# Causal self-attention followed by a top-two mixture-of-experts feed-forward layer

A Trainium2 kernel in raw Bass, and a series of changes to it. Each change is traced through the code, then its result is given.

The kernel runs as three blocks in which each engine has its own instruction stream and only explicit semaphores order one engine against another. In the first block the engines walk one shared `plan` of items covering weight preparation, attention over 128-row tiles, the second normalisation, routing, and scattering of rows to per-expert regions of `xs` in DRAM. The second block loops over 256-row expert tiles, loads rows and weights into two alternating buffer sets, runs the two-layer expert network and scatters the results to `yk`. The third block loads the two expert rows of each token into the `yt` ring, weighs and adds them, applies `W_out` and adds `xall`. Large products are formed by `mm3` from a high and a low part of each operand, and counting semaphores such as `misc_done`, `moe_done` and `res_done` guard reused buffers and PSUM banks.

## The inputs

The reference program's inputs, by name, type and shape:

~~~text
L0_attn_x: float32 [1, 4096, 256]
L0_attn_Qw: float32 [256, 256]
L0_attn_Kw: float32 [256, 256]
L0_attn_Vw: float32 [256, 256]
L0_ffn_W_in: float32 [256, 256]
L0_ffn_b_in: float32 [256]
L0_ffn_W_gate: float32 [256, 8]
L0_ffn_b_gate: float32 [8]
L0_ffn_W1: float32 [8, 256, 1024]
L0_ffn_b1: float32 [8, 1024]
L0_ffn_W2: float32 [8, 1024, 256]
L0_ffn_b2: float32 [8, 256]
L0_ffn_W_out: float32 [256, 256]
L0_ffn_b_out: float32 [256]
~~~

## The kernel

This version passes the check below. Parts that the changes do not touch are left out, as marked.

~~~python
from contextlib import ExitStack
import concourse.bass as bass
from concourse import mybir
F32 = mybir.dt.float32
F32R = mybir.dt.float32r
BF16 = mybir.dt.bfloat16
I32 = mybir.dt.int32
U32 = mybir.dt.uint32
ALU = mybir.AluOpType
ACT = mybir.ActivationFunctionType
AX = mybir.AxisListType
P = 128
EPS = 1e-5
NEG = -3.0e38
RSQRT_SEED = 0x5F3759DF
def rows_bcast(dram, n):
    return dram.rearrange("(a n) -> a n", a=1).partition_broadcast(n).rearrange("p a n -> p (a n)")
def mm3(pe, out, w, m, start, stop):
    pe.matmul(out, w[0], m[0], start=start, stop=False)
    pe.matmul(out, w[0], m[1], start=False, stop=False)
    return pe.matmul(out, w[1], m[0], start=False, stop=stop)
def make_plan(NT):
    NH = NT // 2
# ... lines 24 to 26 left out
    groups = [[g(h) for g in group] for h in range(NH) for group in (
        [lambda h: ("ln2", h, 0)],
        [lambda h: ("ln2", h, 1)],
        [lambda h: ("ln2", h, 2)],
        [lambda h: ("fT", h)],
        [lambda h: ("t", h, 0), lambda h: ("t", h, 1)],
        [lambda h: ("route", h, 0), lambda h: ("route", h, 1), lambda h: ("route", h, 2)],
        [lambda h: ("pre", h)],
        [lambda h: ("place", h, 0), lambda h: ("place", h, 1), lambda h: ("place", h, 2)])]
    fins, loads, last_fT = 0, 0, -1
    def ffn_group():
        nonlocal loads, last_fT
        out = []
        if groups and (groups[0][0][0] != "ln2" or groups[0][0][1] < loads):
            out = groups.pop(0)
            if out[0][0] == "fT":
                last_fT = out[0][1]
        if loads < NH and 2 * loads + 1 < fins and loads - 1 <= last_fT:
            out = out + [("ld2", loads)]
            loads += 1
        return out
# ... lines 48 to 50 left out
    while next_b < NT or groups or finished:
# ... lines 52 to 79 left out
        for n, (j, c) in enumerate(slots):
            if scores:
                plan.append(scores.pop(0))
            plan.append(("tp", j, c))
            if exps:
                plan.append(exps.pop(0))
            if last_pv:
                plan.append(last_pv)
            last_pv = ("pv", j, c)
            upto = (n + 1) * len(ahead) // len(slots)
            plan += ahead[placed:upto] + ffn_group()
            placed = upto
        plan += ahead[placed:] + scores + exps
        if not slots:
            plan += ffn_group()
        plan += late[:1]
        late = late[1:]
        s += 1
    return plan
def build_kernel(nc, x_in, Qw, Kw, Vw, W_in, b_in, W_gate, b_gate, W1, b1, W2, b2, W_out, b_out, out):
    S, D = x_in.shape[1], x_in.shape[2]
    E, F = W1.shape[0], W1.shape[2]
    K2 = 2
    NT = S // P
    NH = NT // 2
    DC = D // P
    CH = 4 * P
    NCH = S // CH
    HC = F // P
    TS = 2 * P
    REGION = S + TS
    NTILES = (K2 * S + E * (TS - 1)) // TS
    ROW = D + 1
    NOWHERE = 1.0e6
    SCALE = 1.0 / float(D) ** 0.5
    NS = 10
    GW = D + E
# ... lines 117 to 119 left out
    xs = nc.dram_tensor("routed_rows", [E * REGION + TS, ROW], F32).ap()
    yk = nc.dram_tensor("expert_rows", [K2 * S, D], F32).ap()
    x2d = nc.dram_tensor("x_after_attention", [S, D], F32).ap()
# ... lines 123 to 126 left out
    KINDS = ("wT", "M", "G", "xT", "qm", "v", "fT", "t", "pre")
    HILO = ("M", "xT", "qm", "v", "fT")
# ... lines 129 to 137 left out
    with ExitStack() as keep:
        def sbk(name, shape, dt):
            return keep.enter_context(nc.sbuf_tensor(name, shape, dt))
        def sem(name):
            return keep.enter_context(nc.semaphore(name))
# ... lines 143 to 152 left out
        in_w2 = [sem(f"in_w2{p}") for p in range(2)]
        def keep_warm(pe, bank, n):
            for _ in range(n):
                pe.matmul(bank[:, 0:P], ident[:], ident[:], start=True, stop=True)
        with ExitStack() as ctx:
            def sb(name, shape, dt):
                return ctx.enter_context(nc.sbuf_tensor(name, shape, dt))
            ps_s = [ctx.enter_context(nc.psum_tensor(f"ps_s{k}", [P, CH], F32)) for k in range(2)]
            ps_t = [ctx.enter_context(nc.psum_tensor(f"ps_t{k}", [P, CH], F32)) for k in range(2)]
            ps_o = [ctx.enter_context(nc.psum_tensor(f"ps_o{k}", [P, CH], F32)) for k in range(2)]
            ps_m = [ctx.enter_context(nc.psum_tensor(f"ps_m{k}", [P, CH], F32)) for k in range(2)]
            xT = [sb(f"xT{k}", [P, DC, S], F32R) for k in "hl"]
            V = [sb(f"V{k}", [P, NT, D], F32R) for k in "hl"]
            QT = [[sb(f"QT{p}{k}", [P, DC, 2 * P], F32R) for k in "hl"] for p in range(2)]
            PT = [[sb(f"PT{p}{k}", [P, CH], F32R) for k in "hl"] for p in range(2)]
# ... lines 168 to 215 left out
            tabj = sb("tabj", [1, E, E], F32)
            base255 = sb("base255", [P, E], F32)
            tabi = sb("tabi", [1, E], I32)
            f32 = lambda ap: ap.bitcast(F32)
            wraw = [scores[:, NS - 1 - k, :].rearrange("p (c n) -> p c n", c=DC) for k in (3, 2, 0, 4)]
            wTr = [scores[:, NS - 1 - k, :].rearrange("p (c n) -> p c n", c=DC) for k in (5, 6, 1)]
            bin_wide = scores[:, NS - 3, 0:DC * P].rearrange("p (c n) -> p c n", c=DC)
            flat = scores[0:1, :, :].rearrange("p s n -> p (s n)")
            oneh = flat[:, 0:2 * NTILES * E].rearrange("p (k t e) -> p k t e", k=2, e=E)
            tabf = flat[:, 2 * NTILES * E:2 * NTILES * E + 4 * NTILES].rearrange("p (k t) -> p k t", k=4)
            assert 2 * NTILES * E + 4 * NTILES <= (NS - 8) * CH
            w_in = sem("w_in")
            attn_w_in = sem("attn_w_in")
            x_ld = [sem(f"x_ld{p}") for p in range(2)]
            res_ld = [sem(f"res_ld{p}") for p in range(2)]
            consts = sem("consts")
            vchain = sem("vchain")
            pchain = sem("pchain")
            var_ready = [sem(f"var_ready{k}") for k in (1, 2)]
# ... lines 235 to 265 left out
            N_W = 6
            pad2 = pad[:].unsqueeze(1).to_broadcast([P, 2, ROW])
            def padding(eng, e):
                r = eng.snap(eng.value_load(pad_row[0:1, e:e + 1], min_val=0, max_val=E * REGION - TS))
                eng.dma_start(xs[bass.ds(r, TS), :].rearrange("(p a) d -> p a d", a=2), pad2).then_inc(padded, 16)
            @block.sync
            def _(sp):
                def load_x(h):
                    sp.dma_start(xn[h % 2][:], x[h * 2 * P:(h + 1) * 2 * P, :].rearrange(
                        "(t p) d -> p t d", p=P)).then_inc(x_ld[h % 2], 16)
                load_x(0)
                for k, w in enumerate((Qw, Kw, W_in, Vw)):
                    sp.dma_start(wraw[k], w.rearrange("(c p) n -> p c n", p=P)).then_inc(
                        w_in if k == 2 else attn_w_in, 16)
                sp.dma_start(wg[:], W_gate.rearrange("(c p) n -> p c n", p=P)).then_inc(w_in, 16)
                sp.dma_start(bin_row[:], rows_bcast(b_in, P)).then_inc(w_in, 16)
                sp.dma_start(bgate[:], rows_bcast(b_gate, P)).then_inc(w_in, 16)
                for c in range(DC):
                    sp.dma_start(bin_col[:, c:c + 1],
                                 b_in[c * P:(c + 1) * P].rearrange("(p a) -> p a", a=1)).then_inc(w_in, 16)
                for h in range(1, 2):
                    load_x(h)
# ... lines 288 to 308 left out
                sp.wait_ge(pt_full, chunk0[NT])
                sp.dma_start(w1r0, W1[0].rearrange("(c p) n -> p c n", p=P)).then_inc(in_w1[0], 16)
                sp.dma_start(w2r0, W2[0].rearrange("(p c) n -> p c n", c=HC)).then_inc(in_w2[0], 16)
                sp.dma_start(xs[E * REGION:E * REGION + TS, :].rearrange("(p a) d -> p a d", a=2),
                             pad2).then_inc(padded, 16)
                sp.wait_ge(counted, 1)
                for e in range(E // 2):
                    padding(sp, e)
                for p in range(2):
                    sp.wait_ge(x2_stored[p], 16 * NH)
                sp.wait_ge(padded, 16 * (E + 1))
            @block.gpsimd
            def _(pool):
                done = [0]
                def link(ins):
                    done[0] += 1
                    ins.then_inc(pchain, 1)
                    pool.wait_ge(pchain, done[0])
                link(pool.memset(ident[:], 0.0))
                pool.affine_select(out=ident[:], in_=ident[:], compare_op=ALU.not_equal, fill=1.0, base=0,
                                   pattern=[[-1, P]], channel_multiplier=1).then_inc(consts, 1)
                link(pool.memset(causal[:], 0.0))
                pool.affine_select(out=causal[:, CH - P:], in_=causal[:, CH - P:], compare_op=ALU.is_ge, fill=NEG,
                                   base=0, pattern=[[-1, P]], channel_multiplier=1).then_inc(consts, 1)
                link(pool.memset(before[:], 0.0))
                pool.affine_select(out=before[:], in_=before[:], compare_op=ALU.is_ge, fill=1.0, base=0,
                                   pattern=[[-1, P]], channel_multiplier=1).then_inc(consts, 1)
                pool.memset(ones[:], 1.0).then_inc(consts, 1)
                link(pool.memset(earlier[:], 0.0))
                pool.affine_select(out=earlier[:], in_=earlier[:], compare_op=ALU.is_ge, fill=1.0, base=0,
                                   pattern=[[-1, E], [1, E]], channel_multiplier=0).then_inc(consts, 1)
                pool.iota(target_i[:], pattern=[[2 * P, NT], [1, K2]], base=0,
                          channel_multiplier=2).then_inc(consts, 1)
                pool.iota(base_i[:], pattern=[[REGION, E]], base=0, channel_multiplier=0).then_inc(consts, 1)
                pool.iota(tau_i[:], pattern=[[1, NTILES]], base=0, channel_multiplier=0).then_inc(consts, 1)
                link(pool.memset(pad[:], 0.0))
                pool.memset(pad[:, D:ROW], NOWHERE).then_inc(consts, 1)
                for it in plan:
                    if it[0] == "route" and it[2] == 0:
                        h = it[1]
                        pool.wait_ge(misc_done, job[("t", h, 1)] + 1)
                        for s in range(2):
                            pool.tensor_copy(trow[:, s, 1, 0:D], trow[:, s, 0, 0:D]).then_inc(t_ready, 1)
                        pool.wait_ge(wdone, 1)
                        pool.tensor_copy(trow[:, :, :, D], target[:, 2 * h:2 * h + 2, :]).then_inc(t_ready, 1)
                    elif it[0] == "place" and it[2] == 1:
                        h = it[1]
                        pool.wait_ge(slots_ready, h + 1)
                        pool.wait_ge(t_ready, 3 * (h + 1))
                        for s in range(2):
                            for k in range(K2):
                                pool.indirect_dma_start(
                                    xs, bass.IndirectOffsetOnAxis(ap=slot[:, 2 * h + s, k:k + 1], axis=0),
                                    trow[:, s, k, :], None, bounds_check=E * REGION - 1).then_inc(scattered, 16)
                pool.wait_ge(scattered, 16 * 2 * K2 * NH)
            @block.scalar
            def _(act):
                act.preload_act_table_set("natural_log_exp_and_others")
                def hi(it, dst):
                    act.wait_ge(misc_full, job[it] + 1)
                    w = dst.free_size()
                    src = ps_m[job[it] % 2][:, 0:w]
                    if len(dst.shape) == 3:
                        src = src.rearrange("p (c n) -> p c n", c=dst.shape[1])
                    nc.scalar.copy(dst, src).then_inc(misc_hi, 1)
                for it in plan:
                    if it[0] == "Vw":
                        act.wait_ge(attn_w_in, 16 * 3)
                        nc.scalar.copy(Vws[0][:], wraw[3]).then_inc(wcast, 1)
                    elif it[0] == "Wi":
                        act.wait_ge(w_in, 16 * N_W)
                        nc.scalar.copy(Wi[0][:, :, 0:D], wraw[2]).then_inc(wcast, 1)
                    elif it[0] == "M":
                        hi(it, Mw[0][:])
                    elif it[0] == "xT":
                        hi(it, xT[0][:, :, it[1] * 2 * P:(it[1] + 1) * 2 * P])
                    elif it[0] == "qm":
                        hi(it, QT[it[1] % 2][0][:])
                    elif it[0] == "v":
# ... lines 388 to 390 left out
                    elif it[0] == "ex":
                        _, i, c = it
                        g = chunk0[i] + c
                        w, _w = width(i, c)
                        act.wait_ge(max_ready, i + 1)
                        p = scores[:, g % NS, 0:w]
                        nc.scalar.activation(p, p, ACT.Exp, bias=negm[:, i:i + 1], scale=SCALE,
                                             accum_out=lsum[:, i, c:c + 1]).then_inc(exp_done, 1)
                    elif it[0] == "tp":
                        _, i, c = it
                        g = chunk0[i] + c
                        w, _w = width(i, c)
                        act.wait_ge(pt_full, g + 1)
                        if g >= 2:
                            act.wait_ge(pv_done, g - 1)
                        nc.scalar.copy(PT[g % 2][0][:, 0:w], ps_t[g % 2][:, 0:w]).then_inc(pt_hi, 1)
                    elif it[0] in ("ln1", "ln2") and it[2] == 1:
                        k = int(it[0] == "ln2")
                        act.wait_ge(var_ready[k], it[1] + 1)
                        nc.scalar.activation(nw[k][:, 1, :], nw[k][:, 0, :], ACT.Ln).then_inc(log_done[k], 1)
                        act.wait_ge(log_done[k], it[1] + 1)
                        nc.scalar.activation(nw[k][:, 2, :], nw[k][:, 1, :], ACT.Exp,
                                             scale=-0.5).then_inc(rstd_guess[k], 1)
                    elif it[0] == "route" and it[2] == 2:
                        act.wait_ge(gate_diff, it[1] + 1)
                        nc.scalar.activation(ge[:], gd[:], ACT.Exp).then_inc(gate_exp, 1)
                act.wait_ge(counted, 1)
                for e in range(E // 2, E):
                    padding(nc.scalar, e)
            @block.tensor
            def _(pe):
                def bank(it):
                    n = job[it]
                    if n >= 2:
                        pe.wait_ge(misc_done, n - 1)
                    return ps_m[n % 2]
                pe.wait_ge(consts, 1)
                keep_warm(pe, ps_o[0], 16)
                pe.wait_ge(consts, 9)
                for it in plan:
                    kind = it[0]
                    if kind == "wT":
                        if it[1] == 0:
                            pe.wait_ge(attn_w_in, 16 * 3)
                        elif it[1] == 2:
                            pe.wait_ge(w_in, 16 * N_W)
                        ps = bank(it)
                        for ce in range(DC):
                            for cd in range(DC):
                                at = ce * D + cd * P
                                last = pe.transpose(ps[:, at:at + P], wraw[it[1]][:, cd, ce * P:(ce + 1) * P],
                                                    ident[:])
                        last.then_inc(misc_full, 1)
                    elif kind == "M":
                        pe.wait_ge(misc_done, job[("wT", 1)] + 1)
                        ps = bank(it)
                        for cd in range(DC):
                            for ce in range(DC):
                                last = pe.matmul(ps[:, cd * D:(cd + 1) * D], wTr[0][:, ce, cd * P:(cd + 1) * P],
                                                 wTr[1][:, ce, :], start=(ce == 0), stop=(ce == DC - 1))
                        last.then_inc(misc_full, 1)
                    elif kind == "G":
                        pe.wait_ge(misc_done, job[("wT", 2)] + 1)
                        ps = bank(it)
                        pe.wait_ge(wdone, 3)
                        for cd in range(DC + 1):
                            for ce in range(DC):
                                w = wTr[2][:, ce, cd * P:(cd + 1) * P] if cd < DC else bin_wide[:, ce, :]
                                last = pe.matmul(ps[:, cd * E:(cd + 1) * E], w, wg[:, ce, :],
                                                 start=(ce == 0), stop=(ce == DC - 1))
                        last.then_inc(misc_full, 1)
# ... lines 462 to 481 left out
                                           [m[:, c1, c2 * P:(c2 + 1) * P] for m in Mw],
                                           [t[:, c1, h * 2 * P:(h + 1) * 2 * P] for t in xT],
                                           c1 == 0, c1 == DC - 1)
                        last.then_inc(misc_full, 1)
                    elif kind == "v":
                        h = it[1]
                        pe.wait_ge(vw_lo, 1)
                        ps = bank(it)
                        for s in range(2):
                            for c in range(DC):
                                at = (2 * h + s) * P
                                last = mm3(pe, ps[:, s * D:(s + 1) * D], [t[:, c, at:at + P] for t in xT],
                                           [w[:, c, :] for w in Vws], c == 0, c == DC - 1)
                        last.then_inc(misc_full, 1)
                    elif kind == "t":
                        _, h, s = it
                        pe.wait_ge(misc_done, job[("fT", h)] + 1)
                        pe.wait_ge(wdone, 5)
                        ps = bank(it)
                        for c in range(DC):
# ... lines 502 to 543 left out
                                pe.wait_ge(fin_done, i - 1)
                        for k in range(w // P):
                            kt = c * 4 + k
                            last = mm3(pe, ps_o[i % 2][:, 0:D], [p[:, k * P:(k + 1) * P] for p in PT[g % 2]],
                                       [v[:, kt, :] for v in V], kt == 0, kt == i)
                        last.then_inc(pv_done, 1)
            @block.vector
            def _(dve):
                done = [0]
                def link(ins):
                    done[0] += 1
                    ins.then_inc(vchain, 1)
                    dve.wait_ge(vchain, done[0])
# ... lines 557 to 575 left out
                def lo(it, dst, hi_part):
                    dve.wait_ge(misc_hi, hijob[it] + 1)
                    src = ps_m[job[it] % 2][:, 0:dst.free_size()].rearrange("p (c n) -> p c n", c=dst.shape[1])
                    dve.tensor_tensor(dst, src, f32(hi_part), ALU.subtract).then_inc(misc_done, 1)
                dve.wait_ge(consts, 9)
                dve.tensor_copy(target[:], target_i[:]).then_inc(wdone, 1)
                dve.tensor_copy(tau[:], tau_i[:])
                dve.tensor_scalar(base255[:], base_i[:], -float(TS - 1), None, ALU.add)
                dve.tensor_copy(base[:], base_i[:]).then_inc(wdone, 1)
                dve.wait_ge(wdone, 2)
                link(dve.tensor_copy(cnt[:], base[:]))
                for it in plan:
                    kind = it[0]
                    if kind == "Vw":
                        dve.wait_ge(wcast, 1)
                        dve.tensor_tensor(Vws[1][:], wraw[3], f32(Vws[0][:]), ALU.subtract).then_inc(vw_lo, 1)
                    elif kind == "Wi":
                        dve.wait_ge(w_in, 16 * N_W)
                        for c in range(DC):
                            last = dve.tensor_copy(bin_wide[:, c, :], bin_col[:, c:c + 1].to_broadcast([P, P]))
                        last.then_inc(wdone, 1)
                        dve.wait_ge(wcast, 2)
                        dve.tensor_tensor(Wi[1][:, :, 0:D], wraw[2], f32(Wi[0][:, :, 0:D]),
                                          ALU.subtract).then_inc(wdone, 1)
                    elif kind == "wT":
                        dve.wait_ge(misc_full, job[it] + 1)
# ... lines 602 to 605 left out
                    elif kind == "G":
# ... lines 607 to 610 left out
                        dve.tensor_tensor(Wi[1][:, :, D:GW], g2, f32(Wi[0][:, :, D:GW]),
                                          ALU.subtract).then_inc(wdone, 1)
                        dve.tensor_tensor(gate_bias[:], ps[:, DC * E:(DC + 1) * E], bgate[:],
                                          ALU.add).then_inc(misc_done, 1)
# ... lines 615 to 641 left out
                    elif kind == "qk":
# ... lines 643 to 646 left out
                        if g >= NS:
                            dve.wait_ge(pt_full, g - NS + 1)
                        diag = c == i // 4
                        mask = causal[:, CH - w:] if diag else causal[:, 0:1].to_broadcast([P, w])
# ... lines 651 to 755 left out
        XG = 8
# ... lines 757 to 763 left out
        with ExitStack() as ctx:
            def sb(name, shape, dt):
                return ctx.enter_context(nc.sbuf_tensor(name, shape, dt))
            ps_x = ctx.enter_context(nc.psum_tensor("ps_x", [P, CH], F32))
            NHB = 3
            ps_h = [ctx.enter_context(nc.psum_tensor(f"ps_h{k}", [P, CH], F32)) for k in range(NHB)]
            ps_e = [[ctx.enter_context(nc.psum_tensor(f"ps_e{p}{s}", [P, CH], F32)) for s in range(2)]
                    for p in range(2)]
            HQ = HC // 2
# ... lines 773 to 814 left out
            def _(sp):
                def load(t, p, head):
                    r = sp.snap(sp.value_load(tile_row[0:1, bass.ds(t, 1)], min_val=0, max_val=E * REGION))
                    e = sp.snap(sp.value_load(tile_expert[0:1, bass.ds(t, 1)], min_val=0, max_val=E - 1))
                    if not head:
                        done = sp.snap(t - 1)
                        q1 = sp.snap(DC * (t - 1))
                        q2 = sp.snap(HQ * (t - 1))
                        sp.wait_ge(xt_full, done)
                        sp.wait_ge(idx_done, done)
                    sp.dma_start(xr[p][:], xs[bass.ds(r, TS), :].rearrange("(a q) d -> q a d", q=P))\
                      .then_inc(in_x[p], 16)
                    if not head:
                        sp.wait_ge(w1_lo, q1)
                    sp.dma_start(w1r[p], W1[bass.ds(e, 1), :, :].rearrange("a (c q) n -> q (a c) n", q=P))\
                      .then_inc(in_w1[p], 16)
                    if not head:
                        sp.wait_ge(w2_lo, q2)
                    sp.dma_start(w2r[p], W2[bass.ds(e, 1), :, :].rearrange("a (q c) n -> q (a c) n", c=HC))\
                      .then_inc(in_w2[p], 16)
                    if not head:
                        sp.wait_ge(e_out, done)
                    sp.dma_start(b1s[p][:], b1[bass.ds(e, 1), :].rearrange("a (q c) -> q (a c)", c=HC))\
                      .then_inc(in_b[p], 16)
                    sp.dma_start(b2s[p][:], b2[bass.ds(e, 1), :].partition_broadcast(P).rearrange(
                        "q a n -> q (a n)")).then_inc(in_b[p], 16)
                sp.dma_start(xr[0][:], xs[0:TS, :].rearrange("(a q) d -> q a d", q=P)).then_inc(in_x[0], 16)
                sp.dma_start(b1s[0][:], b1[0].rearrange("(q c) -> q c", c=HC)).then_inc(in_b[0], 16)
                sp.dma_start(b2s[0][:], rows_bcast(b2[0], P)).then_inc(in_b[0], 16)
                load(1, 1, True)
                over_tiles(sp, lambda t, p: load(t, p, False), 2)
                sp.dma_start(wor[:], W_out.rearrange("(c p) n -> p c n", p=P)).then_inc(wo_in, 16)
                sp.dma_start(bo[:], rows_bcast(b_out, P)).then_inc(wo_in, 16)
                for g in range(NT // XG):
                    sp.dma_start(xall[:, g * XG:(g + 1) * XG, :], x2d[g * XG * P:(g + 1) * XG * P, :].rearrange(
                        "(t p) d -> p t d", p=P)).then_inc(xall_in, 16)
            @block.gpsimd
            def _(pool):
                def store(t, p, head):
                    if not head:
                        pool.wait_ge(e_stored[p], 32 * half(t))
                    pool.wait_ge(in_x[p], 16 * (half(t) + 1))
                    pool.tensor_copy(eidx[p][:], xr[p][:, :, D]).then_inc(idx_done, 1)
                    pool.wait_ge(idx_done, t + 1)
                    pool.wait_ge(e_out, t + 1)
                    for s in range(2):
                        pool.indirect_dma_start(
                            yk, bass.IndirectOffsetOnAxis(ap=eidx[p][:, s:s + 1], axis=0), esb[p][:, s, :], None,
                            bounds_check=K2 * S - 1, oob_is_err=False).then_inc(e_stored[p], 16)
                for t in range(NTILES):
                    store(t, t % 2, t < 2)
                for p in range(2):
                    pool.wait_ge(e_stored[p], 32 * ((NTILES - p + 1) // 2))
            @block.scalar
            def _(act):
                def split_w1(t, p, c):
                    if c == 0:
                        act.wait_ge(in_w1[p], 16 * (half(t) + 1))
                    nc.scalar.copy(w1[p][0][:, c].rearrange("q h m -> q m h"),
                                   w1r[p][:, c, :].rearrange("q (m h) -> q m h", h=HC)).then_inc(w1_hi, 1)
                def split_w2(t, p, q):
                    if q == 0:
                        act.wait_ge(in_w2[p], 16 * (half(t) + 1))
                    nc.scalar.copy(w2[p][0][:, 2 * q:2 * q + 2, :], w2r[p][:, 2 * q:2 * q + 2, :]).then_inc(w2_hi, 1)
                def rows_hi(t):
                    act.wait_ge(xt_full, t + 1)
                    nc.scalar.copy(xrT[0][:], ps_x[:].rearrange("q (c n) -> q c n", c=DC)).then_inc(xt_hi, 1)
                def tile(t, p, last):
                    for q in range(HQ):
                        if q == 0:
                            act.wait_ge(in_b[p], 32 * (half(t) + 1))
                        act.wait_ge(hid_full, t * HQ + (q + 1))
                        for k in range(2):
                            h = 2 * q + k
                            r = nc.scalar.activation(mid[:, h, :], ps_h[q % 2][:, k * TS:(k + 1) * TS], ACT.Relu,
                                                     bias=b1s[p][:, h:h + 1])
                        r.then_inc(relu_done, 1)
                        if not last and q < DC:
                            split_w1(t + 1, 1 - p, q)
                    if not last:
                        rows_hi(t + 1)
                        for q in range(HQ):
                            split_w2(t + 1, 1 - p, q)
                for c in range(DC):
                    split_w1(0, 0, c)
                rows_hi(0)
                for q in range(HQ):
                    split_w2(0, 0, q)
                n = (NTILES - 1) // 2
                with act.Fori(0, n) as j:
                    for k in range(2):
                        tile(j * 2 + k, k, False)
                for t in range(2 * n, NTILES):
                    tile(t, t % 2, t == NTILES - 1)
                act.wait_ge(wo_in, 32)
                nc.scalar.copy(wo[0][:], wor[:]).then_inc(wo_hi, 1)
            @block.tensor
            def _(pe):
# ... lines 913 to 921 left out
                def tile(t, p, first, head, last_tile):
                    for q in range(HQ):
                        if not first:
                            pe.wait_ge(relu_done, t * HQ + (q - 1))
                        elif q >= 2:
                            pe.wait_ge(relu_done, q - 1)
                        if q == 0:
                            pe.wait_ge(xt_lo, t + 1)
                            pe.wait_ge(w1_lo, DC * (t + 1))
                        for k in range(2):
                            h = 2 * q + k
                            for c in range(DC):
                                last = mm3(pe, ps_h[q % 2][:, k * TS:(k + 1) * TS], [w[:, c, h, :] for w in w1[p]],
                                           [x_[:, c, :] for x_ in xrT], c == 0, c == DC - 1)
                        last.then_inc(hid_full, 1)
                    if not last_tile:
                        rows(t + 1, 1 - p, False)
                    for q in range(HQ):
                        pe.wait_ge(mid_lo, t * HQ + (q + 1))
                        if q == 0:
                            pe.wait_ge(w2_lo, HQ * (t + 1))
                            if not head:
                                pe.wait_ge(e_out, t - 1)
                        for h in (2 * q, 2 * q + 1):
                            for s in range(2):
                                last = mm3(pe, ps_e[p][s][:, 0:D], [m[:, h, s * P:(s + 1) * P] for m in midT],
                                           [w[:, h, :] for w in w2[p]], h == 0, h == HC - 1)
                    last.then_inc(e_full, 1)
                keep_warm(pe, ps_e[0][0], 24)
                rows(0, 0, True)
                tile(0, 0, True, True, False)
                tile(1, 1, False, True, False)
                n = (NTILES - 3) // 2
                with pe.Fori(0, n) as j:
                    for k in range(2):
                        tile(j * 2 + (k + 2), k, False, False, False)
                for t in range(2 + 2 * n, NTILES):
                    tile(t, t % 2, False, False, t == NTILES - 1)
            @block.vector
            def _(dve):
                def split_w1(t, p, c):
                    dve.wait_ge(w1_hi, DC * t + (c + 1))
                    dve.tensor_tensor(w1[p][1][:, c].rearrange("q h m -> q m h"),
                                      w1r[p][:, c, :].rearrange("q (m h) -> q m h", h=HC),
                                      f32(w1[p][0][:, c]).rearrange("q h m -> q m h"),
# ... lines 967 to 976 left out
                def tile(t, p, head, last):
                    for q in range(HQ):
                        at = slice(2 * q, 2 * q + 2)
                        dve.wait_ge(relu_done, t * HQ + (q + 1))
                        dve.tensor_copy(midT[0][:, at, :], mid[:, at, :]).then_inc(mid_hi, 1)
                        dve.wait_ge(mid_hi, t * HQ + (q + 1))
                        dve.tensor_tensor(midT[1][:, at, :], mid[:, at, :], f32(midT[0][:, at, :]),
                                          ALU.subtract).then_inc(mid_lo, 1)
                        if not last and q < DC:
                            split_w1(t + 1, 1 - p, q)
                    if not last:
                        rows_lo(t + 1)
                        for q in range(HQ):
                            split_w2(t + 1, 1 - p, q)
                    if not head:
                        dve.wait_ge(e_stored[p], 32 * half(t))
                    dve.wait_ge(e_full, t + 1)
                    for s in range(2):
                        r = dve.tensor_tensor(esb[p][:, s, :], ps_e[p][s][:, 0:D], b2s[p][:], ALU.add)
                    r.then_inc(e_out, 1)
# ... lines 997 to 1006 left out
                        tile(j * 2 + (k + 2), k, False, False)
                for t in range(2 + 2 * n, NTILES):
                    tile(t, t % 2, False, t == NTILES - 1)
        with ExitStack() as ctx:
            def sb(name, shape, dt):
                return ctx.enter_context(nc.sbuf_tensor(name, shape, dt))
            NB, NR = 6, 3
            ps_c = [ctx.enter_context(nc.psum_tensor(f"ps_c{k}", [P, CH], F32)) for k in range(NR)]
            ps_y = [ctx.enter_context(nc.psum_tensor(f"ps_y{k}", [P, CH], F32)) for k in range(NR)]
            yt = [sb(f"yt{p}", [P, 2, K2, D], F32) for p in range(NB)]
            part = [sb(f"part{p}", [P, 2, D], F32) for p in range(NR)]
            moe = [sb(f"moe{p}", [P, 2, D], F32) for p in range(NR)]
            moeT = [[sb(f"moeT{p}{k}", [P, DC, 2, P], F32R) for k in "hl"] for p in range(NR)]
# ... lines 1020 to 1031 left out
            stored = [sem(f"stored{p}") for p in range(NR)]
            block = ctx.enter_context(nc.Block())
            def rows_of(dram, h):
                return dram[h * 2 * P:(h + 1) * 2 * P, :].rearrange("(t p) d -> p t d", p=P)
            @block.sync
            def _(sp):
                def load(h):
                    if h >= NB:
                        sp.wait_ge(moe_done, h - NB + 1)
                    sp.dma_start(yt[h % NB][:].rearrange("p t k d -> p t (k d)"),
                                 yk[h * 4 * P:(h + 1) * 4 * P, :].rearrange(
                                     "(t p k) d -> p t (k d)", p=P, k=K2)).then_inc(y_in[h % NB], 16)
                for h in range(NB):
                    load(h)
                for k in range(NH):
                    if k + NB < NH + 2 and k >= 2:
                        load(k + NB - 2)
                    sp.wait_ge(res_done, k + 1)
                    sp.dma_start(rows_of(y_out, k), res[k % NR][:]).then_inc(stored[k % NR], 16)
                for p in range(NR):
                    sp.wait_ge(stored[p], 16 * ((NH - p + NR - 1) // NR))
            @block.gpsimd
            def _(pool):
                pool.wait_ge(wo_in, 32)
                pool.wait_ge(xall_in, 16 * (NT // XG))
                for h in range(NH):
                    xt = xall[:, 2 * h:2 * h + 2, :]
                    pool.tensor_tensor(xt, xt,
                                       bo[:].unsqueeze(1).to_broadcast([P, 2, D]), ALU.add).then_inc(xb_done, 1)
            @block.scalar
            def _(act):
                def weigh(h):
                    act.wait_ge(y_in[h % NB], 16 * (h // NB + 1))
                    if h >= NR:
                        act.wait_ge(moe_done, h - NR + 1)
                    for t in range(2):
                        last = nc.scalar.activation(part[h % NR][:, t, :], yt[h % NB][:, t, 0, :], ACT.Copy,
                                                    scale=route_w[:, 2 * h + t, 0:1])
                    last.then_inc(part_done, 1)
                weigh(0)
                weigh(1)
                for h in range(NH):
                    if h + 2 < NH:
                        weigh(h + 2)
                    act.wait_ge(mt_full, h + 1)
                    if h >= NR:
                        act.wait_ge(y_full, h - NR + 1)
                    nc.scalar.copy(moeT[h % NR][0][:].rearrange("p c t m -> p (c t m)"),
                                   ps_c[h % NR][:]).then_inc(mt_hi, 1)
            @block.tensor
            def _(pe):
                keep_warm(pe, ps_c[0], 24)
                for h in range(NH + 1):
                    if h < NH:
                        pe.wait_ge(moe_done, h + 1)
                        if h >= NR:
                            pe.wait_ge(mt_lo, h - NR + 1)
                        for c in range(DC):
                            for t in range(2):
                                at = (c * 2 + t) * P
                                last = pe.transpose(ps_c[h % NR][:, at:at + P], moe[h % NR][:, t, c * P:(c + 1) * P],
                                                    ident[:])
                        last.then_inc(mt_full, 1)
                    if h >= 1:
                        k = h - 1
                        pe.wait_ge(mt_lo, k + 1)
                        if k == 0:
                            pe.wait_ge(wo_lo, 1)
                        if k >= NR:
                            pe.wait_ge(res_done, k - NR + 1)
                        for t in range(2):
                            for c in range(DC):
                                last = mm3(pe, ps_y[k % NR][:, t * D:(t + 1) * D],
                                           [m[:, c, t, :] for m in moeT[k % NR]],
                                           [w[:, c, :] for w in wo], c == 0, c == DC - 1)
                        last.then_inc(y_full, 1)
            @block.vector
            def _(dve):
                def weigh(h):
                    b = h % NB
                    if h >= NR:
                        dve.wait_ge(mt_full, h - NR + 1)
                    dve.wait_ge(part_done, h + 1)
                    for t in range(2):
                        last = dve.scalar_tensor_tensor(moe[h % NR][:, t, :], yt[b][:, t, 1, :],
                                                        route_w[:, 2 * h + t, 1:2], part[h % NR][:, t, :],
                                                        ALU.mult, ALU.add)
                    last.then_inc(moe_done, 1)
                dve.wait_ge(wo_hi, 1)
                dve.tensor_tensor(wo[1][:], wor[:], f32(wo[0][:]), ALU.subtract).then_inc(wo_lo, 1)
                weigh(0)
                for h in range(NH + 1):
                    if h + 1 < NH:
                        weigh(h + 1)
                    if h < NH:
                        dve.wait_ge(mt_hi, h + 1)
                        dve.tensor_tensor(moeT[h % NR][1][:].rearrange("p c t m -> p (c t m)"), ps_c[h % NR][:],
                                          f32(moeT[h % NR][0][:]).rearrange("p c t m -> p (c t m)"),
                                          ALU.subtract).then_inc(mt_lo, 1)
                    if h >= 1:
                        k = h - 1
                        dve.wait_ge(y_full, k + 1)
                        dve.wait_ge(xb_done, k + 1)
                        if k >= NR:
                            dve.wait_ge(stored[k % NR], 16 * (k // NR))
                        dve.tensor_tensor(res[k % NR][:].rearrange("p t d -> p (t d)"), ps_y[k % NR][:],
                                          xall[:, 2 * k:2 * k + 2, :].rearrange("p t d -> p (t d)"),
                                          ALU.add).then_inc(res_done, 1)
_INS = ['L0_attn_x', 'L0_attn_Qw', 'L0_attn_Kw', 'L0_attn_Vw', 'L0_ffn_W_in', 'L0_ffn_b_in', 'L0_ffn_W_gate',
        'L0_ffn_b_gate', 'L0_ffn_W1', 'L0_ffn_b1', 'L0_ffn_W2', 'L0_ffn_b2', 'L0_ffn_W_out', 'L0_ffn_b_out']
_OUTS = [((1, 4096, 256), 'float32')]
def kernel(**inputs):
# ... lines 1144 to 1149 left out
    for name in _INS:
        a = _np.ascontiguousarray(inputs[name])
        arrays[f"in_{name}_dram"] = a
        args.append(nc.dram_tensor(f"in_{name}_dram", a.shape, _mybir.dt.from_np(a.dtype), kind="ExternalInput").ap())
    for i, (shape, dtype) in enumerate(_OUTS):
        dt = _mybir.dt.from_np(_np.dtype(dtype))
        args.append(nc.dram_tensor(f"out_{i}_dram", shape, dt, kind="ExternalOutput").ap())
# ... lines 1157 to 1161 left out
~~~

## The check

Each version is built for the chip and then run in the instruction-level simulator with its race detector on. The run must end, and the outputs must be finite and agree with the reference within bounds. A version can fail by a data race (a PSUM bank conflict among them), a semaphore race, a deadlock, NaN or inf, wrong values, a read of memory that it has not written, or a refusal by the build. The simulator fills memory that was never written with NaN and refuses most reads of bytes that still belong to an earlier tile.

## Change 1, to the kernel above

This one passes the check and is taken as given; a later change starts from it.

~~~diff
--- before.py
+++ after.py
@@ -30,8 +30,8 @@
         [lambda h: ("ln2", h, 2)],
         [lambda h: ("fT", h)],
         [lambda h: ("t", h, 0), lambda h: ("t", h, 1)],
-        [lambda h: ("route", h, 0), lambda h: ("route", h, 1), lambda h: ("route", h, 2)],
-        [lambda h: ("pre", h)],
+        [lambda h: ("route", h, 0)], [lambda h: ("route", h, 1)],
+        [lambda h: ("route", h, 2), lambda h: ("pre", h)],
         [lambda h: ("place", h, 0), lambda h: ("place", h, 1), lambda h: ("place", h, 2)])]
     fins, loads, last_fT = 0, 0, -1
     def ffn_group():
@@ -83,11 +83,12 @@
             plan.append(("tp", j, c))
             if exps:
                 plan.append(exps.pop(0))
+            upto = (n + 1) * len(ahead) // len(slots)
+            plan += ahead[placed:upto]
             if last_pv:
                 plan.append(last_pv)
             last_pv = ("pv", j, c)
-            upto = (n + 1) * len(ahead) // len(slots)
-            plan += ahead[placed:upto] + ffn_group()
+            plan += ffn_group()
             placed = upto
         plan += ahead[placed:] + scores + exps
         if not slots:
@@ -225,7 +226,8 @@
             tabf = flat[:, 2 * NTILES * E:2 * NTILES * E + 4 * NTILES].rearrange("p (k t) -> p k t", k=4)
             assert 2 * NTILES * E + 4 * NTILES <= (NS - 8) * CH
             w_in = sem("w_in")
-            attn_w_in = sem("attn_w_in")
+            qk_w_in = sem("qk_w_in")
+            v_w_in = sem("v_w_in")
             x_ld = [sem(f"x_ld{p}") for p in range(2)]
             res_ld = [sem(f"res_ld{p}") for p in range(2)]
             consts = sem("consts")
@@ -274,9 +276,8 @@
                     sp.dma_start(xn[h % 2][:], x[h * 2 * P:(h + 1) * 2 * P, :].rearrange(
                         "(t p) d -> p t d", p=P)).then_inc(x_ld[h % 2], 16)
                 load_x(0)
-                for k, w in enumerate((Qw, Kw, W_in, Vw)):
-                    sp.dma_start(wraw[k], w.rearrange("(c p) n -> p c n", p=P)).then_inc(
-                        w_in if k == 2 else attn_w_in, 16)
+                for k, w, arrived in ((0, Qw, qk_w_in), (1, Kw, qk_w_in), (3, Vw, v_w_in), (2, W_in, w_in)):
+                    sp.dma_start(wraw[k], w.rearrange("(c p) n -> p c n", p=P)).then_inc(arrived, 16)
                 sp.dma_start(wg[:], W_gate.rearrange("(c p) n -> p c n", p=P)).then_inc(w_in, 16)
                 sp.dma_start(bin_row[:], rows_bcast(b_in, P)).then_inc(w_in, 16)
                 sp.dma_start(bgate[:], rows_bcast(b_gate, P)).then_inc(w_in, 16)
@@ -373,7 +374,7 @@
                     nc.scalar.copy(dst, src).then_inc(misc_hi, 1)
                 for it in plan:
                     if it[0] == "Vw":
-                        act.wait_ge(attn_w_in, 16 * 3)
+                        act.wait_ge(v_w_in, 16)
                         nc.scalar.copy(Vws[0][:], wraw[3]).then_inc(wcast, 1)
                     elif it[0] == "Wi":
                         act.wait_ge(w_in, 16 * N_W)
@@ -424,16 +425,11 @@
                     if n >= 2:
                         pe.wait_ge(misc_done, n - 1)
                     return ps_m[n % 2]
-                pe.wait_ge(consts, 1)
-                keep_warm(pe, ps_o[0], 16)
+                pe.wait_ge(w_in, 16 * N_W)
                 pe.wait_ge(consts, 9)
                 for it in plan:
                     kind = it[0]
                     if kind == "wT":
-                        if it[1] == 0:
-                            pe.wait_ge(attn_w_in, 16 * 3)
-                        elif it[1] == 2:
-                            pe.wait_ge(w_in, 16 * N_W)
                         ps = bank(it)
                         for ce in range(DC):
                             for cd in range(DC):
@@ -547,6 +543,7 @@
                             last = mm3(pe, ps_o[i % 2][:, 0:D], [p[:, k * P:(k + 1) * P] for p in PT[g % 2]],
                                        [v[:, kt, :] for v in V], kt == 0, kt == i)
                         last.then_inc(pv_done, 1)
+                keep_warm(pe, ps_o[0], 38)
             @block.vector
             def _(dve):
                 done = [0]
@@ -947,7 +944,7 @@
                                 last = mm3(pe, ps_e[p][s][:, 0:D], [m[:, h, s * P:(s + 1) * P] for m in midT],
                                            [w[:, h, :] for w in w2[p]], h == 0, h == HC - 1)
                     last.then_inc(e_full, 1)
-                keep_warm(pe, ps_e[0][0], 24)
+                keep_warm(pe, ps_e[0][0], 12)
                 rows(0, 0, True)
                 tile(0, 0, True, True, False)
                 tile(1, 1, False, True, False)
@@ -957,6 +954,7 @@
                         tile(j * 2 + (k + 2), k, False, False, False)
                 for t in range(2 + 2 * n, NTILES):
                     tile(t, t % 2, False, False, t == NTILES - 1)
+                keep_warm(pe, ps_x, 16)
             @block.vector
             def _(dve):
                 def split_w1(t, p, c):
@@ -1010,7 +1008,7 @@
         with ExitStack() as ctx:
             def sb(name, shape, dt):
                 return ctx.enter_context(nc.sbuf_tensor(name, shape, dt))
-            NB, NR = 6, 3
+            NB, NR = 8, 3
             ps_c = [ctx.enter_context(nc.psum_tensor(f"ps_c{k}", [P, CH], F32)) for k in range(NR)]
             ps_y = [ctx.enter_context(nc.psum_tensor(f"ps_y{k}", [P, CH], F32)) for k in range(NR)]
             yt = [sb(f"yt{p}", [P, 2, K2, D], F32) for p in range(NB)]
@@ -1044,8 +1042,8 @@
                 for h in range(NB):
                     load(h)
                 for k in range(NH):
-                    if k + NB < NH + 2 and k >= 2:
-                        load(k + NB - 2)
+                    if k + NB < NH:
+                        load(k + NB)
                     sp.wait_ge(res_done, k + 1)
                     sp.dma_start(rows_of(y_out, k), res[k % NR][:]).then_inc(stored[k % NR], 16)
                 for p in range(NR):
@@ -1080,7 +1078,7 @@
                                    ps_c[h % NR][:]).then_inc(mt_hi, 1)
             @block.tensor
             def _(pe):
-                keep_warm(pe, ps_c[0], 24)
+                keep_warm(pe, ps_c[0], 20)
                 for h in range(NH + 1):
                     if h < NH:
                         pe.wait_ge(moe_done, h + 1)
~~~

## Change 2, on top of change 1

~~~diff
--- before.py
+++ after.py
@@ -425,11 +425,16 @@
                     if n >= 2:
                         pe.wait_ge(misc_done, n - 1)
                     return ps_m[n % 2]
-                pe.wait_ge(w_in, 16 * N_W)
+                pe.wait_ge(consts, 1)
+                keep_warm(pe, ps_o[0], 10)
                 pe.wait_ge(consts, 9)
                 for it in plan:
                     kind = it[0]
                     if kind == "wT":
+                        if it[1] == 0:
+                            pe.wait_ge(qk_w_in, 16 * 2)
+                        elif it[1] == 2:
+                            pe.wait_ge(w_in, 16 * N_W)
                         ps = bank(it)
                         for ce in range(DC):
                             for cd in range(DC):
@@ -438,6 +443,7 @@
                                                     ident[:])
                         last.then_inc(misc_full, 1)
                     elif kind == "M":
+                        keep_warm(pe, ps_o[0], 4)
                         pe.wait_ge(misc_done, job[("wT", 1)] + 1)
                         ps = bank(it)
                         for cd in range(DC):
~~~

This change replaces PE's opening wait on w_in with a keep_warm run and waits on qk_w_in and w_in inside "wT", and adds a keep_warm before "M". Two things are to be checked: whether every weight PE reads is covered by a wait for its own load, and whether ps_o[0] holds no live "pv" result when the keep_warm before "M" writes it.

Two loads, Qw and Kw, add 16 each to qk_w_in, so `pe.wait_ge(qk_w_in, 16 * 2)` at "wT" 0 needs both complete. In the kernel above, which passes, "wT" 1 likewise has no load wait of its own, so "wT" 0 precedes "wT" 1 and its wait covers both transposes. Six loads feed w_in: W_in, W_gate, b_in, b_gate and two b_in columns. "wT" 2 waits for all 96, and "G", which reads `wg`, waits for the misc_done of that job. Vw reaches PE only as `Vws`, behind vw_lo, which follows wcast and act's wait on v_w_in. Every weight PE reads is covered.

"M" fills the single `Mw`, which the later projection multiplies with `xT` to give `QT`, scores, `PT` and then "pv". A "pv" result therefore cannot exist before "M". The Trainium skill, "TensorE: Matmul & The Clock Gate", has matmuls complete in program order, so these four warm-up writes end before any "pv". The first one, `kt == 0`, passes start to `mm3` and overwrites all 256 columns, including the 128 written here.

Verdict: it passes the check.

Result: the version passed the check.

## Change 3, on top of change 2

~~~diff
--- before.py
+++ after.py
@@ -313,8 +313,10 @@
                 sp.dma_start(xs[E * REGION:E * REGION + TS, :].rearrange("(p a) d -> p a d", a=2),
                              pad2).then_inc(padded, 16)
                 sp.wait_ge(counted, 1)
-                for e in range(E // 2):
-                    padding(sp, e)
+                for e in range(E):
+                    r = sp.snap(sp.value_load(pad_row[0:1, e:e + 1], min_val=0, max_val=E * REGION - TS))
+                    sp.dma_start(xs[bass.ds(r, TS), :].rearrange("(p a) d -> p a d", a=2),
+                                 pad2).then_inc(padded, 16)
                 for p in range(2):
                     sp.wait_ge(x2_stored[p], 16 * NH)
                 sp.wait_ge(padded, 16 * (E + 1))
@@ -365,6 +367,9 @@
             @block.scalar
             def _(act):
                 act.preload_act_table_set("natural_log_exp_and_others")
+                act.wait_ge(w_in, 16 * N_W)
+                nc.scalar.copy(Vws[0][:], wraw[3]).then_inc(wcast, 1)
+                nc.scalar.copy(Wi[0][:, :, 0:D], wraw[2]).then_inc(wcast, 1)
                 def hi(it, dst):
                     act.wait_ge(misc_full, job[it] + 1)
                     w = dst.free_size()
@@ -373,13 +378,7 @@
                         src = src.rearrange("p (c n) -> p c n", c=dst.shape[1])
                     nc.scalar.copy(dst, src).then_inc(misc_hi, 1)
                 for it in plan:
-                    if it[0] == "Vw":
-                        act.wait_ge(v_w_in, 16)
-                        nc.scalar.copy(Vws[0][:], wraw[3]).then_inc(wcast, 1)
-                    elif it[0] == "Wi":
-                        act.wait_ge(w_in, 16 * N_W)
-                        nc.scalar.copy(Wi[0][:, :, 0:D], wraw[2]).then_inc(wcast, 1)
-                    elif it[0] == "M":
+                    if it[0] == "M":
                         hi(it, Mw[0][:])
                     elif it[0] == "xT":
                         hi(it, xT[0][:, :, it[1] * 2 * P:(it[1] + 1) * 2 * P])
@@ -415,9 +414,6 @@
                     elif it[0] == "route" and it[2] == 2:
                         act.wait_ge(gate_diff, it[1] + 1)
                         nc.scalar.activation(ge[:], gd[:], ACT.Exp).then_inc(gate_exp, 1)
-                act.wait_ge(counted, 1)
-                for e in range(E // 2, E):
-                    padding(nc.scalar, e)
             @block.tensor
             def _(pe):
                 def bank(it):
~~~

This change issues all E padding writes from sp and moves the scalar engine's copies into Vws[0] and Wi[0] ahead of its plan loop, behind one wait on w_in. Two things are to be checked: whether Vw has landed in wraw[3] before the copy into Vws[0] reads it, and whether all E padding writes are complete before the next block reads xs.

On sp's queue Vw is issued immediately before W_in, and both move 128 partitions. The Trainium skill, "DMA: Bandwidth & Descriptors", gives such a copy all 16 SDMA engines and makes each engine's semaphore increment a write that lands only after every earlier write of that engine. Six loads feed w_in with 16 each, 96 in total, and `act.wait_ge(w_in, 16 * N_W)` asks for 96, so all 16 increments of W_in are among them. Each of those follows its engine's share of Vw, so `wraw[3]` is complete when act copies it. Sp issues these loads without waiting for act, and the copies still raise wcast to 1 for `Vws[0]` and 2 for `Wi[0]`, the counts dve awaits.

The tail write and the E padding writes each add 16 to padded, all now from sp. `sp.wait_ge(counted, 1)` still precedes every `value_load` of `pad_row`. `sp.wait_ge(padded, 16 * (E + 1))` then needs the full count of all E + 1 transfers. In the next block only sp's own `dma_start` lines load from `xs`, and sp reaches them after that wait.

Verdict: it passes the check.

Result: the version passed the check.

## Change 4, on top of change 2

~~~diff
--- before.py
+++ after.py
@@ -960,7 +960,6 @@
                         tile(j * 2 + (k + 2), k, False, False, False)
                 for t in range(2 + 2 * n, NTILES):
                     tile(t, t % 2, False, False, t == NTILES - 1)
-                keep_warm(pe, ps_x, 16)
             @block.vector
             def _(dve):
                 def split_w1(t, p, c):
@@ -1014,7 +1013,7 @@
         with ExitStack() as ctx:
             def sb(name, shape, dt):
                 return ctx.enter_context(nc.sbuf_tensor(name, shape, dt))
-            NB, NR = 8, 3
+            NB, NR = 6, 3
             ps_c = [ctx.enter_context(nc.psum_tensor(f"ps_c{k}", [P, CH], F32)) for k in range(NR)]
             ps_y = [ctx.enter_context(nc.psum_tensor(f"ps_y{k}", [P, CH], F32)) for k in range(NR)]
             yt = [sb(f"yt{p}", [P, 2, K2, D], F32) for p in range(NB)]
@@ -1039,19 +1038,15 @@
                 return dram[h * 2 * P:(h + 1) * 2 * P, :].rearrange("(t p) d -> p t d", p=P)
             @block.sync
             def _(sp):
-                def load(h):
+                for h in range(NH + NB):
                     if h >= NB:
-                        sp.wait_ge(moe_done, h - NB + 1)
-                    sp.dma_start(yt[h % NB][:].rearrange("p t k d -> p t (k d)"),
-                                 yk[h * 4 * P:(h + 1) * 4 * P, :].rearrange(
-                                     "(t p k) d -> p t (k d)", p=P, k=K2)).then_inc(y_in[h % NB], 16)
-                for h in range(NB):
-                    load(h)
-                for k in range(NH):
-                    if k + NB < NH:
-                        load(k + NB)
-                    sp.wait_ge(res_done, k + 1)
-                    sp.dma_start(rows_of(y_out, k), res[k % NR][:]).then_inc(stored[k % NR], 16)
+                        k = h - NB
+                        sp.wait_ge(res_done, k + 1)
+                        sp.dma_start(rows_of(y_out, k), res[k % NR][:]).then_inc(stored[k % NR], 16)
+                    if h < NH:
+                        sp.dma_start(yt[h % NB][:].rearrange("p t k d -> p t (k d)"),
+                                     yk[h * 4 * P:(h + 1) * 4 * P, :].rearrange(
+                                         "(t p k) d -> p t (k d)", p=P, k=K2)).then_inc(y_in[h % NB], 16)
                 for p in range(NR):
                     sp.wait_ge(stored[p], 16 * ((NH - p + NR - 1) // NR))
             @block.gpsimd
@@ -1084,7 +1079,6 @@
                                    ps_c[h % NR][:]).then_inc(mt_hi, 1)
             @block.tensor
             def _(pe):
-                keep_warm(pe, ps_c[0], 20)
                 for h in range(NH + 1):
                     if h < NH:
                         pe.wait_ge(moe_done, h + 1)
~~~

This change drops the keep_warm runs on ps_x and ps_c[0], lowers NB from 8 to 6, and interleaves the yt loads with the res stores in one sp loop. Two things are to be checked: whether the wait on res_done protects yt[h % NB] from being reloaded while either engine still reads it, and whether six loads in advance suffice for every awaited res_done to arrive.

Tile k occupies `yt[k % 6]`. Its act read ends in part_done, attached to the second activation of a strict FIFO engine. Dve waits for part_done k + 1, reads the other half and raises moe_done to k + 1. PE's transposes of tile k wait for that count, and mt_full, mt_hi, mt_lo and y_full follow in turn before dve's final add raises res_done to k + 1. Sp reloads the slot at h = k + 6, directly behind `sp.wait_ge(res_done, k + 1)` and the store of res k. Neither act nor dve is still reading it.

For k = 0 the loads 0 to 5 are out when sp waits for res_done 1. Dve reaches that add in iteration 1, behind weigh(2) and mt_hi 2, and act's copy for mt_hi 2 stands behind its weigh(3). In general tile k + 3 is needed and k + 5 is issued, with loads ending at 15 and stores running on to h = 21. The add's own `stored` wait concerns res k - 3, which sp stored at h = k + 3. The dropped keep_warm runs signal no semaphore, so every awaited res_done arrives.

Verdict: it passes the check.

Result: the version passed the check.
